# A change to a kernel

A Trainium2 kernel in raw Bass. Each change is traced through the code before it is run; then its result is given, and at the end why.

## The inputs

From the reference program:

~~~python
kernel_name = 'mk_recurrent_d1_jaxref_r4_8a5df0'
~~~

The reference program's inputs, by name, type and shape:

~~~text
L0_attn_hidden_states: float32 [8, 512, 512]
L0_attn_Wqkv_w: float32 [4096, 512]
L0_attn_Wqkv_b: float32 [4096]
L0_attn_lambda_q1: float32 [128]
L0_attn_lambda_k1: float32 [128]
L0_attn_lambda_q2: float32 [128]
L0_attn_lambda_k2: float32 [128]
L0_attn_subln_w: float32 [256]
L0_attn_out_w: float32 [512, 2048]
L0_attn_out_b: float32 [512]
L0_ffn_weight: float32 [512, 512]
L0_ffn_bias: float32 [512]
~~~

## The kernel

This version passes the check below. Parts that the changes do not touch are left out, as marked.

~~~python
import math
from collections import namedtuple
from contextlib import ExitStack
import concourse.bass as bass
from concourse import mybir
F32 = mybir.dt.float32
F16 = mybir.dt.float16
BF16 = mybir.dt.bfloat16
I32 = mybir.dt.int32
ALU = mybir.AluOpType
ACT = mybir.ActivationFunctionType
AX = mybir.AxisListType
MAX_REDUCE = bass.bass_isa.ReduceOp.max
P = 128
B, S, HID = 8, 512, 512
NT = S // P
NC = HID // P
G = 4
CH = 4096
D = 128
E = 2 * D
QC, KC, VC = 0, 16, 24
OC = 16
STEPS = 8
NS = G * STEPS
LAYER = 1
LAMBDA_INIT = 0.8 - 0.6 * math.exp(-0.3 * LAYER)
EPS = 1e-5
HID_ROOT = math.sqrt(HID) * 1.001
EXP_MASK = 0x7F800000
X_SCALE = 16.0
ON_SCALE = 2.0 ** 11
SQ_SCALE = 2.0 ** -4 / ON_SCALE
MASKED = -2.0 ** 126
BIG = 2.0 ** 127
AHEAD = 3
PH = 4 - AHEAD
ROUND = (22 << 23) + (1 << 22)
QUANT = 6
QLINKS = 5
QUANT_AT = {(s + ds, slot): [(k + a, op) for a, op in ops] for s, k in ((1, 0), (3, 2)) for ds, slot, ops in (
    (0, "maxima", [(0, 0), (0, 1), (0, 2), (0, 3)]),
    (0, "projected", [(0, 4), (0, 5), (1, 0), (1, 1), (1, 2), (1, 3)]),
    (1, "projected", [(1, 4), (1, 5)]))}
NORM_AT = {7: range(NT)}
X_STEP = 5
FFN_STEP = 20
W_STEP = STEPS
PROJ_AT = (0, 0, 1, 2, 3, 4, 6, 7)
PROJ = [("k", 0), ("k", 1), ("q", 0), ("q", 1), ("q", 2), ("q", 3), ("v", 0), ("v", 1)]
LAST_PIECES = [[(0, 1), (1, 2), (2, 3), (3, 4), (4, 6), (6, 9), (9, 12), (12, 16)], [(0, 16)]]
LAST_STEP = 3 * STEPS - 2
def schedule(has_prev, has_next):
    steps = [[] for _ in range(NS)]
    for g in (1, 2, 3):
        at = PROJ_AT if g < 3 else (0, 0, 1, 1, 2, 3, 3, 4)
        for s, (kind, j) in zip(at, PROJ):
            steps[(g - 1) * STEPS + s].append((kind, g, j))
    for k in range(NT):
        if has_prev:
            steps[2 * k + 1].append(("out", 0, k))
        first = FFN_STEP + k if has_next else LAST_STEP + 2 * k
        steps[first + 1].append(("ffn", 0, k))
    if has_next:
        last = 3 * STEPS
        for s, (kind, j) in zip(PROJ_AT, PROJ):
            steps[last + s].append((kind, 0, j))
    else:
        pieces = [(k, p) for k in range(NT - 2) for p in range(len(LAST_PIECES[k]))]
        for s, (k, p) in enumerate(pieces):
            steps[LAST_STEP + s].insert(0, ("last", p, k))
    return steps
PROLOGUE = [(kind, 0, j) for kind, j in PROJ]
X_SPLIT = {16: 0, 18: 1, 21: 2, 22: 3}
X_TURN = {21: (0, 1), 22: (2,), 23: (3,)}
Fill = namedtuple("Fill", "kind g j n hi v ffn gate out bank prev")
def plan():
    n = hi = v = ffn = 0
    used, held, bank = [-1, -1], None, 1
    rows = []
    for b in range(-1, B):
        steps = schedule(b > 0, b < B - 1) if b >= 0 else [PROLOGUE]
        for step in steps:
            row = []
            for kind, g, j in step:
                gate = 4 * b + j
                out = 4 * b + (j if kind == "last" else j - NT)
                bank = held if kind == "last" and g else 1 - (bank if held is None else held)
                row.append(Fill(kind, g, j, n, hi, v, ffn, gate, out, bank, used[bank]))
                if kind == "last":
                    held = bank if LAST_PIECES[j][g][1] < OC else None
                used[bank] = n
                n += 1
                hi += kind in ("q", "k")
                v += kind == "v"
                ffn += kind == "ffn"
            rows.append(row)
    end = []
    for k in (NT - 2, NT - 1):
        bank = 1 - bank
        end.append(Fill("out", 0, k, n, 0, 0, 0, 0, (B - 1) * NT + k, bank, used[bank]))
        used[bank] = n
        n += 1
    return rows[0], rows[1:], end
FIRST, PLAN, END = plan()
LAST_FFN = [-1] + [f.n for row in PLAN for f in row if f.kind == "ffn"]
assert len(FIRST) % 2 == 0
NSTEPS = B * NS
def place(n):
    return n // NS, n % NS // STEPS, n % STEPS, (n % STEPS // 2 + 1) * P
def fill_of(kind, b, g, j):
    rows = [FIRST, *PLAN]
    lo = max(0, b * NS + 1 - (NS // 4 if g == 0 and kind in ("q", "k", "v") else 0))
    for row in rows[lo:lo + NS + NS // 4]:
        for f in row:
            if (f.kind, f.g, f.j) == (kind, g, j):
                return f.n
    raise KeyError((kind, b, g, j))
WB = 2 * NC * G
OB = OC * HID // 512
SETUP_BANKS = 4
def setup_order():
    order = [("w", n) for n in range(8)]
    i = 0
    for n in range(8, WB):
        order.append(("w", n))
        if n % 3 == 2 and n >= 14:
            order.append(("fill", i))
            i += 1
    return order + [("fill", m) for m in range(i, len(PROLOGUE))] + [("scores", 0)] + [("o", n) for n in range(OB)] \
        + [("ahead", 0)]
def build(nc, x_d, wqkv_d, bqkv_d, lq1_d, lk1_d, lq2_d, lk2_d, sub_d, ow_d, ob_d, fw_d, fb_d, out_d):
# ... lines 133 to 135 left out
    with ctx:
        def sb(name, shape, dt):
            return ctx.enter_context(nc.sbuf_tensor(name, shape, dt))
        def sem(name):
            return ctx.enter_context(nc.semaphore(name))
        wqkv = sb("wqkv", [P, 2, NC, CH], F16)
        wout = sb("wout", [P, 2, OC, HID], F16)
        wffn = sb("wffn", [P, NC, HID], BF16)
        xT = sb("xT", [P, 2, NC, S], F16)
        heads = sb("heads", [P, 8192], F32)
        qkv = sb("qkv", [P, 8192], F32)
        oT = heads[:].bitcast(F16).rearrange("p (c s t) -> p c s t", s=2, c=OC)
        qkv16 = qkv[:].bitcast(F16).rearrange("p (u n) -> p u n", u=2)
        qT = [qkv16[:, u, 0:4096].rearrange("p (s c t) -> p s c t", s=2, c=4) for u in range(2)]
        kT = [qkv16[:, u, 4096:6144].rearrange("p (s c t) -> p s c t", s=2, c=2) for u in range(2)]
        vv = [qkv16[:, u, 6144:8192].rearrange("p (s k e) -> p s k e", s=2, k=NT) for u in range(2)]
        xin = sb("xin", [P, NT, HID], F32)
        aq = sb("aq", [P, NT, HID], BF16)
        aqT = sb("aqT", [P, NC, P], BF16)
        gate = sb("gate", [P, NT, HID], F32)
        pp = sb("pp", [P, S], F32)
        ph = sb("ph", [P, PH, 2 * S], F16)
        pT = sb("pT", [P, AHEAD, 2 * NT, P], F16)
        on = sb("on", [P, 2, 2, 2, P], F16)
        junk = sb("junk", [P, E], BF16)
        v32 = sb("v32", [P, 2, E], F32)
        res = sb("res", [P, HID], F32)
        xres = sb("xres", [P, HID], F32)
        ident = sb("ident", [P, P], F32)
        mask = sb("mask", [P, S], BF16)
        vbias = sb("vbias", [P, G, E], F32)
        obias = sb("obias", [P, HID], F32)
        fbias = sb("fbias", [P, HID], F32)
        bnat = v32[0:34, 0, 0:P]
        lam4, lam2 = pp, v32[:, 1, :]
        t2 = v32[:].rearrange("p a e -> p (a e)")
        xh = [t[:].bitcast(F16).rearrange("p (s h) -> p s h", s=2) for t in (res, xres)]
        spare = pT[:, 1, :, :].rearrange("p c t -> p (c t)").bitcast(F32)
        bT = spare[:, 0:34]
        babs, bgrp, bound = [spare[:, 64 + 32 * t:96 + 32 * t].rearrange("p (g c) -> p g c", g=G) for t in range(3)]
        amax = sb("amax", [P, G, 8], F32)
        scl = sb("scl", [P, G, 8], F32)
        bsc = sb("bsc", [P, G, 8], F32)
        ssc = sb("ssc", [P, 16], F32)
        small = sb("small", [P, 64], F32)
        neglam, sigma, cout = small[:, 0:1], small[:, 1:2], small[:, 2:3]
        eg = small[:, 4:8]
        subs = small[:, 8:10]
        minushalf = small[:, 10:11]
        eps = small[:, 11:12]
# ... lines 186 to 204 left out
        ps = ctx.enter_context(nc.psum_tensor("ps", [P, 8, 512], F32))
# ... lines 206 to 216 left out
        res_free = sem("res_free")
# ... lines 218 to 245 left out
        oT_done = [sem(f"oT_done{h}") for h in range(2)]
        fill_done = sem("fill_done")
        fill_hi = sem("fill_hi")
        fill_free = sem("fill_free")
# ... lines 250 to 252 left out
        tanh_one = sem("tanh_one")
        gate_done = sem("gate_done")
        gated = sem("gated")
        summed = sem("summed")
        stat1 = sem("stat1")
        stat2 = sem("stat2")
        veps = sem("veps")
        rstd_done = sem("rstd_done")
        centred = sem("centred")
        xn_done = sem("xn_done")
        xh_hi = sem("xh_hi")
        xh_lo = sem("xh_lo")
        xT_done = [sem(f"xT_done{u}") for u in range(2)]
        aT_done = sem("aT_done")
        wT_done = sem("wT_done")
        q_link = sem("q_link")
        step_done = sem("step_done")
        q_added = sem("q_added")
        round_done = sem("round_done")
        q_done = sem("q_done")
        block = ctx.enter_context(nc.Block())
        def wait(eng, s, value):
            if isinstance(value, int) and value <= 0:
                return
            eng.wait_ge(s, value)
        def slot(kind, n):
            t = n if kind == "w" else n + 4
            base = qkv if t < 8 else heads
            return base[:, (t % 8) * 1024:(t % 8 + 1) * 1024].rearrange("p (a n) -> p a n", a=2)
        def setup_bank(m):
            return ps[:, 4 + m % SETUP_BANKS, :]
        def tile_chunk(n):
            g, kind = n // 4, n % 4
            return [KC + 2 * g, QC + 4 * g, QC + 4 * g + 2, VC + 2 * g][kind]
        def chunk_of(kind, g, j):
            return {"q": QC + 4 * g, "k": KC + 2 * g, "v": VC + 2 * g}[kind] + j
        def scol(kind, g, j):
            return {"k": 0, "q": 2, "v": 6}[kind] + (j if kind != "v" else 0)
        def dst(kind, g, j, part):
            return (qT if kind == "q" else kT)[g % 2][:, part, j, :]
        @block.sync
        def _(sp):
            sp.dma_start(bnat[0:32, :], bqkv_d.rearrange("(c p) -> c p", p=P)).then_inc(ld_small, 16)
            sp.dma_start(bnat[32:34, :], sub_d.rearrange("(c p) -> c p", p=P)).then_inc(ld_small, 16)
            def load_w(n):
                c = tile_chunk(n)
                sp.dma_start(slot("w", n), wqkv_d[c * P:(c + 2) * P, :].rearrange("(a p) h -> p a h", p=P))\
                  .then_inc(ld_w[n], 16)
            sp.dma_start(xin[:], x_v[0]).then_inc(ld_x, 16)
            for n, v in enumerate((lq1_d, lk1_d, lq2_d, lk2_d)):
                sp.dma_start(lam4[:, n * D:(n + 1) * D], v.partition_broadcast(P)).then_inc(ld_lam, 16)
            for n in range(4):
                load_w(n)
            sp.dma_start(vbias[:].rearrange("p g e -> p (g e)"),
                         bqkv_d[VC * P:CH].partition_broadcast(P)).then_inc(ld_bias, 16)
            sp.dma_start(obias[:], ob_d.partition_broadcast(P)).then_inc(ld_bias, 16)
            sp.dma_start(fbias[:], fb_d.partition_broadcast(P)).then_inc(ld_bias, 16)
            def transpose_x(n):
                k = n % NT
                sp.wait_ge(xh_lo, n + 1)
                sp.dma_start_transpose(xT[:, :, :, k * P:(k + 1) * P].rearrange("p s a t -> p (s a) t"),
                                       xh[n % 2].rearrange("p s h -> p (s h)")).then_inc(xT_done[n % 2], 16)
            for k in range(NT):
                transpose_x(k)
            for n in range(4, 16):
                load_w(n)
            sp.dma_start(gate[:], fw_d.rearrange("(k p) h -> p k h", p=P)).then_inc(ld_fw, 16)
            for n in range(8):
                sp.wait_ge(su_sq, n // 4 + 2)
                sp.wait_ge(su_pe, 2 * (n + 5))
                nb, half = n // 2, n % 2
                sp.dma_start(slot("o", n), ow_d[nb * P:(nb + 1) * P, half * 1024:(half + 1) * 1024]
                             .rearrange("p (a n) -> p a n", a=2)).then_inc(ld_ow[n], 16)
            def transpose_p(n):
                w = place(n)[3]
                wait(sp, ph_lo, n + 1)
                wait(sp, pv_done, n - AHEAD + 1)
                sp.dma_start_transpose(pT[:, n % AHEAD, 0:2 * w // P, :], ph[:, n % PH, 0:2 * w])\
                  .then_inc(pT_done[n % AHEAD], 16)
            def transpose_o(n):
                b, g, r, _ = place(n)
                i, h = r // 2, r % 2
                wait(sp, on_lo, n + 1)
                if b and g == 0:
                    sp.wait_ge(fill_done, fill_of("out", b, 0, i) + 1)
                c = 4 * g + 2 * h
                sp.dma_start_transpose(oT[:, c:c + 2, :, i * P:(i + 1) * P].rearrange("p c s t -> p (c s) t"),
                                       on[:, h].rearrange("p c s t -> p (c s t)")).then_inc(oT_done[h], 16)
            def residual(b, k):
                sp.dma_start(xres[:], x_v[b, :, k, :]).then_inc(ld_res, 16)
            def store(b, k):
                sp.wait_ge(summed, b * NT + k + 1)
                sp.dma_start(out_v[b, :, k, :], res[:]).then_inc(res_free, 16)
            for n in range(AHEAD - 1):
                transpose_p(n)
            for n in range(NSTEPS):
                b, s = n // NS, n % NS
                if n + AHEAD - 1 < NSTEPS:
                    transpose_p(n + AHEAD - 1)
                if n == NSTEPS - 1:
                    store(b, 0)
                    residual(b, 1)
                if n:
                    transpose_o(n - 1)
                if s == X_STEP and b + 1 < B:
                    sp.wait_ge(q_done, b * NT + 2 * NT if b else NT)
                    sp.dma_start(xin[:], x_v[b + 1]).then_inc(ld_x, 16)
                if b == 0 and W_STEP < s <= W_STEP + NT:
                    k = s - W_STEP - 1
                    sp.wait_ge(q_done, NT + k + 1)
                    sp.dma_start_transpose(wffn[:, :, k * P:(k + 1) * P], gate[:, k, :].bitcast(BF16)[:, 0:HID])\
                      .then_inc(wT_done, 16)
                for k in X_TURN.get(s, ()) if b + 1 < B else ():
                    if k == 0:
                        sp.wait_ge(fill_done, fill_of("v", b, G - 1, 1) + 1)
                    transpose_x((b + 1) * NT + k)
                for f in PLAN[n + 1] if n + 1 < NSTEPS else ():
                    if f.kind == "ffn":
                        sp.wait_ge(q_done, b * NT + (NT if b else 0) + f.j + 1)
                        wait(sp, fill_done, LAST_FFN[f.gate] + 1)
                        sp.dma_start_transpose(aqT[:], aq[:, f.j, :]).then_inc(aT_done, 16)
                if s == 0 and b:
                    for u in range(2):
                        sp.wait_ge(xT_done[u], 16 * (b + 1) * NT // 2)
                    residual(b - 1, 0)
                if b and s in (3, 5, 7, 9):
                    store(b - 1, (s - 3) // 2)
                    if s < 9:
                        residual(b - 1, (s - 1) // 2)
                if b == B - 1 and s == LAST_STEP:
                    residual(b, 0)
            transpose_o(NSTEPS - 1)
            for k in range(1, NT):
                if k > 1:
                    residual(B - 1, k)
                store(B - 1, k)
            sp.wait_ge(res_free, 16 + 16 * B * NT)
        @block.tensor
        def _(pe):
            mm, tr = nc.tensor.matmul, nc.tensor.transpose
            def split3(out, pairs, start=True, stop=True):
                n = len(pairs)
                for j, ((ah, al), (bh, bl)) in enumerate(pairs):
                    mm(out, ah, bh, start=start and j == 0, stop=False)
                    mm(out, ah, bl, start=False, stop=False)
                    last = mm(out, al, bh, start=False, stop=stop and j == n - 1)
                return last
            def fill(f):
                kind, g, j = f.kind, f.g, f.j
                wait(pe, fill_free, f.prev + 1)
                bank = fbank[f.bank]
                if kind in ("q", "k"):
                    c = chunk_of(kind, g, j)
                    ch = slice(c * P, (c + 1) * P)
                    last = split3(bank, [((wqkv[:, 0, a, ch], wqkv[:, 1, a, ch]), (xT[:, 0, a, :], xT[:, 1, a, :]))
                                         for a in range(NC)])
                elif kind == "v":
                    c = chunk_of(kind, g, 0)
                    ch = slice(c * P, (c + 2) * P)
                    for half in range(2):
                        tok = slice((2 * j + half) * P, (2 * j + half + 1) * P)
                        last = split3(bank[:, half * E:(half + 1) * E],
                                      [((xT[:, 0, a, tok], xT[:, 1, a, tok]), (wqkv[:, 0, a, ch], wqkv[:, 1, a, ch]))
                                       for a in range(NC)])
                elif kind == "ffn":
                    for a in range(NC):
                        last = mm(bank, aqT[:, a, :], wffn[:, a, :], start=a == 0, stop=a == NC - 1)
                else:
                    tok = slice(j * P, (j + 1) * P)
                    pairs = [((oT[:, c, 0, tok], oT[:, c, 1, tok]), (wout[:, 0, c, :], wout[:, 1, c, :]))
                             for c in range(OC)]
                    first, end = LAST_PIECES[j][g] if kind == "last" else (0, OC)
                    heads_in = f.out // NT * (G * NT) + j + 1
                    if first < OC - 4:
                        for h in range(2):
                            pe.wait_ge(oT_done[h], 16 * (heads_in + (G - 2) * NT))
                        last = split3(bank, pairs[first:min(end, OC - 4)], start=first == 0, stop=False)
                    if end == OC:
                        for h in range(2):
                            pe.wait_ge(oT_done[h], 16 * (heads_in + (G - 1) * NT))
                        last = split3(bank, pairs[OC - 4:], start=False)
                last.then_inc(fill_done, 1)
            def scores(n):
                b, g, r, w = place(n)
                i, h = r // 2, r % 2
                if r < 2 and n >= 2:
                    pe.wait_ge(fill_free, fill_of("q", b, g, 2 * h + 1) + 1)
                wait(pe, ph_lo, n - 1)
                for m in range(2):
                    q, k = qT[g % 2], kT[g % 2]
                    tok = slice(i * P, w)
                    out = sc_ps[n % 2][:, m, 0:w]
                    qh, ql = q[:, 0, 2 * h + m, tok], q[:, 1, 2 * h + m, tok]
                    mm(out, qh, k[:, 0, m, 0:w], start=True, stop=False)
                    mm(out, qh, k[:, 1, m, 0:w], start=False, stop=False)
                    last = mm(out, ql, k[:, 0, m, 0:w], start=False, stop=True)
                last.then_inc(scores_done, 1)
            def attend(n):
                b, g, r, w = place(n)
                i, u, t = r // 2, n % 2, n % AHEAD
                if r in (0, 4):
                    pe.wait_ge(v_lo, 8 * b + 2 * g + (1 if r == 0 else 2))
                pe.wait_ge(pT_done[t], 16 * (n // AHEAD + 1))
                wait(pe, on_lo, n - 1)
                v = vv[g % 2]
                split3(o_ps[u], [((pT[:, t, k, :], pT[:, t, i + 1 + k, :]), (v[:, 0, k, :], v[:, 1, k, :]))
                                 for k in range(i + 1)]).then_inc(pv_done, 1)
            pe.wait_ge(consts, 10)
            pe.wait_ge(ld_small, 32)
            tr(ps[:, 7, 0:34], bnat, ident[0:34, 0:34]).then_inc(su_bT, 1)
            pe.wait_ge(su_link, 1)
            for kind, n in setup_order():
                if kind == "fill":
                    if n == 0:
                        for u in range(2):
                            pe.wait_ge(xT_done[u], 16 * NT // 2)
                        pe.wait_ge(su_free, 8)
                    fill(FIRST[n])
                    continue
                if kind == "scores":
                    pe.wait_ge(fill_free, len(PROLOGUE) - 4)
                    scores(0)
                    continue
                if kind == "ahead":
                    pe.wait_ge(su_free, WB + OB)
                    pe.wait_ge(fill_free, len(PROLOGUE) - 2)
                    for a in range(1, AHEAD):
                        scores(a)
                    continue
                m = n + (WB if kind == "o" else 0)
                pe.wait_ge((ld_w if kind == "w" else ld_ow)[n // 2], 16)
                wait(pe, su_free, m - (SETUP_BANKS - 1))
                for c in range(4):
                    last = tr(setup_bank(m)[:, c * P:(c + 1) * P], slot(kind, n // 2)[:, n % 2, c * P:(c + 1) * P], ident[:])
                last.then_inc(su_pe, 1)
            for n in range(NSTEPS):
                b, s = n // NS, n % NS
                if n + AHEAD < NSTEPS:
                    scores(n + AHEAD)
                for f in PLAN[n]:
                    if f.kind == "k" and f.g == 0 and f.j == 0:
                        for u in range(2):
                            pe.wait_ge(xT_done[u], 16 * (b + 2) * NT // 2)
                    elif f.kind == "ffn":
                        pe.wait_ge(wT_done, 16 * NT)
                        pe.wait_ge(aT_done, 16 * (f.gate + 1))
                    fill(f)
                attend(n)
            for f in END:
                fill(f)
        @block.scalar
        def _(act):
            run = nc.scalar.activation
            act.wait_ge(su_req, 1)
            run(lamv[:, 2:4], lamv[:, 0:2], ACT.Exp).then_inc(su_exp, 1)
            def square(n):
                t, a = n // 2, n % 2
                act.wait_ge(ld_w[t], 16)
                c, col = tile_chunk(t) + a, 2 * (t % 4) + a
                ins = run(wqkv[:, 0, :, c * P:(c + 1) * P], slot("w", t)[:, a, :].rearrange("p (a n) -> p a n", a=NC),
                          ACT.Square, accum_out=amax[:, t // 4, col:col + 1])
                if n % 8 == 7:
                    ins.then_inc(su_sq, 1)
            def w_high(n):
                t, a = n // 2, n % 2
                act.wait_ge(su_scale, t // 4 + 1)
                act.wait_ge(su_pe, n + 1)
                c, col = tile_chunk(t) + a, 2 * (t % 4) + a
                run(wqkv[:, 0, :, c * P:(c + 1) * P], setup_bank(n).rearrange("p (a n) -> p a n", a=NC),
                    ACT.Copy, scale=scl[:, t // 4, col:col + 1]).then_inc(su_hi, 1)
            def o_square(t):
                act.wait_ge(ld_ow[t], 16)
                nb, c0 = t // 2, t % 2 * 8
                ins = run(wout[:, 0, c0:c0 + 8, nb * P:(nb + 1) * P],
                          slot("o", t).rearrange("p a (c n) -> p (a c) n", n=P), ACT.Square,
                          accum_out=oamax[:, t:t + 1])
                if t == 7:
                    ins.then_inc(su_sq, 1)
            def o_high(n):
                act.wait_ge(su_scale, G + 1)
                act.wait_ge(su_pe, WB + n + 1)
                nb, c0 = n // 4, n % 4 * 4
                v = setup_bank(WB + n).rearrange("p (c e n) -> p e c n", c=2, e=2)
                w = wout[:, 0, c0:c0 + 4, nb * P:(nb + 1) * P].rearrange("p (c e) n -> p e c n", e=2)
                for e in range(2):
                    last = run(w[:, e], v[:, e], ACT.Copy, scale=subs[:, e:e + 1])
                last.then_inc(su_hi, 1)
            def fill(f):
                kind, g, j, n = f.kind, f.g, f.j, f.n
                bank = fbank[f.bank]
                if kind in ("q", "k"):
                    act.wait_ge(fill_done, n + 1)
                    run(dst(kind, g, j, 0), bank, ACT.Identity, bias=bsc[:, g, scol(kind, g, j):scol(kind, g, j) + 1])\
                        .then_inc(fill_hi, 1)
                elif kind == "v":
                    act.wait_ge(fill_free, n + 1)
                    run(vv[g % 2][:, 0, 2 * j:2 * j + 2, :], v32[:], ACT.Copy).then_inc(v_hi, 1)
                elif kind == "ffn":
                    act.wait_ge(fill_free, n + 1)
                    wait(act, gate_done, f.gate)
                    wait(act, v_lo, f.v)
                    run(t2, gate[:, j, :], ACT.Tanh, scale=0.5).then_inc(tanh_done, 1)
            def exps(n):
                u, w = n % 2, place(n)[3]
                wait(act, eps_done, n - 5)
                for a, m in enumerate((1, 0)):
                    act.wait_ge(max_done, 2 * n + a + 1)
                    sc = sc_ps[u][:, m, 0:w]
                    if m == 0:
                        wait(act, comb_done, n)
                    run(sc if m else pp[:, 0:w], sc, ACT.Exp, bias=ebias[:, u, m:m + 1], scale=-1.0,
                        accum_out=psum_l[:, n % 6, m:m + 1]).then_inc(exp_done, 1)
            def p_hi(n):
                u, w = n % 2, place(n)[3]
                act.wait_ge(comb_done, n + 1)
                if n >= PH:
                    act.wait_ge(pT_done[(n - PH) % AHEAD], 16 * ((n - PH) // AHEAD + 1))
                run(ph[:, n % PH, 0:w], sc_ps[u][:, 1, 0:w], ACT.Copy, scale=sigma).then_inc(ph_hi, 1)
            def square_o(n):
                act.wait_ge(pv_done, n + 1)
                run(junk[:], o_ps[n % 2], ACT.Square, scale=SQ_SCALE, accum_out=sumsq[:, n % 2:n % 2 + 1])\
                    .then_inc(sq_done, 1)
            def normalised(n):
                h = n % 2
                act.wait_ge(norm_done, n + 1)
                wait(act, oT_done[h], 16 * (n // 2))
                run(on[:, h, :, 0, :], o_ps[h].rearrange("p (c t) -> p c t", c=2), ACT.Copy,
                    scale=norm[:, n % 6, 1:2]).then_inc(on_hi, 1)
            def x_hi(n):
                act.wait_ge(xn_done, n + 1)
                if n >= 2:
                    act.wait_ge(xT_done[n % 2], 16 * (n // 2))
                if n % NT == 0 and n:
                    act.wait_ge(res_free, 16 + 16 * (n - NT))
                    act.wait_ge(q_done, 2 * NT)
                run(xh[n % 2][:, 0, :], xin[:, n % NT, :], ACT.Copy, scale=X_SCALE).then_inc(xh_hi, 1)
            for n in range(4):
                square(n)
            for k in range(NT):
                x_hi(k)
            for n in range(4, 8):
                square(n)
            for kind, n in setup_order():
                if kind == "fill":
                    fill(FIRST[n])
                elif kind == "w":
                    if n >= WB - 8:
                        o_square(n - (WB - 8))
# ... lines 601 to 612 left out
            def layer_norm(k, n):
                act.wait_ge(centred, n + 1)
                run(xin[:, k, :], xin[:, k, :], ACT.Identity, scale=rstd[:, n % NT, 1:2], bias=rstd[:, n % NT, 2:3])\
                    .then_inc(xn_done, 1)
            for n in range(NSTEPS):
                b, s = n // NS, n % NS
                late = n and any(f.kind == "out" for f in PLAN[n - 1])
                if n and not late:
                    square_o(n - 1)
                if n + AHEAD - 1 < NSTEPS:
                    p_hi(n + AHEAD - 1)
                if late:
# ... lines 625 to 638 left out
        def _(dve):
            ts, tt, stt = nc.vector.tensor_scalar, nc.vector.tensor_tensor, nc.vector.scalar_tensor_tensor
            links = [0]
            def link(ins):
                links[0] += 1
                ins.then_inc(su_link, 1)
                dve.wait_ge(su_link, links[0])
            def power_scale(out, value, power, done=None):
                link(ts(value, value, 2.0 ** -30, None, ALU.max))
                link(ts(value.bitcast(I32), value.bitcast(I32), EXP_MASK, None, ALU.bitwise_and))
                last = ts(out.bitcast(I32), value.bitcast(I32), -1.0, float((254 + power) << 23), ALU.mult, ALU.add)
                if done is not None:
                    last.then_inc(done, 1)
                    last = nc.vector.memset(apart, 0.0)
                link(last)
            def quantise(op, src, q1, q2, out, n):
                def blk(v):
                    return v.rearrange("p (a n) -> p a n", n=32)
                def wide(v):
                    return v.unsqueeze(2).broadcast_to([P, 16, 32])
                bits, base = am[:].bitcast(I32), n * QLINKS
                if op == 0:
                    wait(dve, round_done, n)
                    ts(q1.bitcast(I32), src.bitcast(I32), EXP_MASK, None, ALU.bitwise_and).then_inc(q_link, 1)
                elif op == 1:
                    nc.vector.tensor_reduce(out=am[:, 0, :], in_=blk(src), axis=AX.X, op=ALU.max,
                                            apply_absolute_value=True).then_inc(q_link, 1)
                elif op == 2:
                    wait(dve, q_link, base + 2)
                    ts(bits[:, 1, :], bits[:, 0, :], EXP_MASK, None, ALU.bitwise_and).then_inc(q_link, 1)
                    wait(dve, q_link, base + 3)
                    ts(bits[:, 2, :], bits[:, 1, :], float(ROUND - (2 << 23)), None, ALU.add).then_inc(q_link, 1)
                elif op == 3:
                    wait(dve, q_link, base + 4)
# ... lines 673 to 678 left out
                else:
                    wait(dve, q_link, base + 5)
                    stt(out=blk(out), in0=wide(am[:, 1, :]), scalar=-1.5, in1=blk(q2), op0=ALU.mult,
                        op1=ALU.max).then_inc(q_done, 1)
            dve.wait_ge(su_bT, 1)
            link(nc.vector.tensor_copy(bT, ps[:, 7, 0:34]))
# ... lines 685 to 706 left out
            def w_low(n):
                t, a = n // 2, n % 2
                dve.wait_ge(su_hi, n + 1)
                c, col = tile_chunk(t) + a, 2 * (t % 4) + a
                stt(out=wqkv[:, 1, :, c * P:(c + 1) * P], in0=setup_bank(n).rearrange("p (a n) -> p a n", a=NC),
                    scalar=scl[:, t // 4, col:col + 1], in1=wqkv[:, 0, :, c * P:(c + 1) * P],
                    op0=ALU.mult, op1=ALU.subtract).then_inc(su_free, 1)
            def o_bound():
                dve.wait_ge(su_sq, G + 1)
                nc.vector.tensor_reduce(out=otmp[:, 1:2], in_=bT[:, 32:34], axis=AX.X, op=ALU.max,
                                        apply_absolute_value=True)
                nc.vector.tensor_reduce(out=otmp[:, 0:1], in_=oamax[:, 0:8], axis=AX.X, op=ALU.max).then_inc(su_req, 1)
            def o_scales():
                dve.wait_ge(su_red, G + 1)
                link(tt(otmp[:, 4:5], otmp[:, 2:3], otmp[:, 3:4], ALU.mult))
                power_scale(otmp[:, 5:6], otmp[:, 4:5], 14)
                ts(subs, bT[:, 32:34], otmp[:, 5:6], 1.0 - LAMBDA_INIT, ALU.mult, ALU.mult).then_inc(su_scale, 1)
                link(nc.vector.reciprocal(otmp[:, 6:7], otmp[:, 5:6]))
                ts(obias[:], obias[:], 0.5, None, ALU.mult)
                link(ts(cout, otmp[:, 6:7], 0.5 / ON_SCALE, None, ALU.mult))
            def o_low(n):
                dve.wait_ge(su_hi, WB + n + 1)
                nb, c0 = n // 4, n % 4 * 4
                v = setup_bank(WB + n).rearrange("p (c e n) -> p e c n", c=2, e=2)
                w = [wout[:, part, c0:c0 + 4, nb * P:(nb + 1) * P].rearrange("p (c e) n -> p e c n", e=2)
                     for part in range(2)]
                for e in range(2):
                    last = stt(out=w[1][:, e], in0=v[:, e], scalar=subs[:, e:e + 1], in1=w[0][:, e],
                               op0=ALU.mult, op1=ALU.subtract)
                last.then_inc(su_free, 1)
# ... lines 737 to 743 left out
            def lambdas():
                dve.wait_ge(su_exp, 1)
                link(tt(lamv[:, 4:5], lamv[:, 2:3], lamv[:, 3:4], ALU.subtract))
                link(ts(lamv[:, 5:6], lamv[:, 4:5], LAMBDA_INIT, None, ALU.add))
                link(ts(neglam, lamv[:, 5:6], -1.0, None, ALU.mult))
                link(tt(lamv[:, 6:7], lamv[:, 5:6], neglam, ALU.max))
                link(ts(lamv[:, 7:8], lamv[:, 6:7], float(S), 1.0, ALU.mult, ALU.add))
                power_scale(sigma, lamv[:, 7:8], 14)
            def layer_norm(k, n, loaded):
                wait(dve, xn_done, n - NT + 1)
                if k == 0:
                    wait(dve, ld_x, loaded)
                nc.vector.bn_stats(stats[:, n % NT, :], xin[:, k, :]).then_inc(stat1, 1)
                wait(dve, stat1, n + 1)
                nc.vector.memset(apart, 0.0)
                nc.vector.bn_aggr(mv[:, n % NT, :], stats[:, n % NT, :]).then_inc(stat2, 1)
            def quantise_x(b, k, op):
                if (k, op) == (0, 0):
                    wait(dve, v_lo, STEPS * b + 2)
                    wait(dve, gate_done, b * NT)
                quantise(op, xin[:, k, :], t2 if b else res[:], xin[:, k, :], aq[:, k, :], b * NT + k + (NT if b else 0))
            def quantise_w(k, op):
                if (k, op) == (0, 0):
                    dve.wait_ge(ld_fw, 16)
                quantise(op, gate[:, k, :], res[:], xres[:], gate[:, k, :].bitcast(BF16)[:, 0:HID], NT + k)
            def fill(f):
                kind, g, j, n = f.kind, f.g, f.j, f.n
                bank = fbank[f.bank]
                if kind in ("q", "k"):
                    dve.wait_ge(fill_hi, f.hi + 1)
                    c = scol(kind, g, j)
                    stt(out=dst(kind, g, j, 1), in0=bank, scalar=bsc[:, g, c:c + 1], in1=dst(kind, g, j, 0),
                        op0=ALU.add, op1=ALU.subtract).then_inc(fill_free, 1)
                elif kind == "v":
                    dve.wait_ge(fill_done, n + 1)
                    wait(dve, v_lo, f.v)
                    wait(dve, gate_done, f.ffn)
                    tt(v32[:], bank.rearrange("p (a e) -> p a e", a=2),
                       vbias[:, g, :].unsqueeze(1).broadcast_to([P, 2, E]), ALU.add).then_inc(fill_free, 1)
                elif kind == "ffn":
                    dve.wait_ge(fill_done, n + 1)
                    wait(dve, gated, f.gate - NT + 1)
                    tt(gate[:, j, :], bank, fbias[:], ALU.add).then_inc(fill_free, 1)
                elif kind == "last" and LAST_PIECES[j][g][1] < OC:
                    dve.wait_ge(fill_done, n + 1)
                    nc.vector.memset(apart, 0.0).then_inc(fill_free, 1)
                else:
                    dve.wait_ge(fill_done, n + 1)
                    dve.wait_ge(res_free, 16 * (f.out + 1))
                    stt(out=res[:], in0=bank, scalar=cout, in1=obias[:], op0=ALU.mult, op1=ALU.add)\
                        .then_inc(fill_free, 1)
            def maxima(n, m):
                b, g, r, w = place(n)
                u = n % 2
                dve.wait_ge(scores_done, n + 1)
                c = 4 * g + 2 * (r % 2) + m
                sc = sc_ps[u][:, m, 0:w]
                nc.vector.tensor_tensor_reduce(sc, sc, mask[:, S - w:S], ssc[:, c:c + 1], BIG, ALU.add, ALU.min,
                                               ebias[:, u, m:m + 1]).then_inc(max_done, 1)
            def combine(n):
                u, w = n % 2, place(n)[3]
                dve.wait_ge(coef_done, n + 1)
                stt(out=sc_ps[u][:, 1, 0:w], in0=sc_ps[u][:, 1, 0:w], scalar=coef[:, u:u + 1], in1=pp[:, 0:w],
                    op0=ALU.mult, op1=ALU.add).then_inc(comb_done, 1)
            def p_lo(n):
                u, w = n % 2, place(n)[3]
                dve.wait_ge(ph_hi, n + 1)
                stt(out=ph[:, n % PH, w:2 * w], in0=sc_ps[u][:, 1, 0:w], scalar=sigma, in1=ph[:, n % PH, 0:w],
                    op0=ALU.mult, op1=ALU.subtract).then_inc(ph_lo, 1)
            def normalised_lo(n):
                h = n % 2
                dve.wait_ge(on_hi, n + 1)
                stt(out=on[:, h, :, 1, :], in0=o_ps[h].rearrange("p (c t) -> p c t", c=2),
                    scalar=norm[:, n % 6, 1:2], in1=on[:, h, :, 0, :], op0=ALU.mult, op1=ALU.subtract)\
                    .then_inc(on_lo, 1)
            for k in range(NT):
                layer_norm(k, k, 16)
                if k == 0:
                    lambdas()
                dve.wait_ge(rstd_done, k + 1)
                ts(xin[:, k, :], xin[:, k, :], mv[:, k, 0:1], rstd[:, k, 1:2], ALU.subtract, ALU.mult)\
                    .then_inc(xn_done, 1)
            def x_lo(n):
                dve.wait_ge(xh_hi, n + 1)
                stt(out=xh[n % 2][:, 1, :], in0=xin[:, n % NT, :], scalar=X_SCALE, in1=xh[n % 2][:, 0, :],
                    op0=ALU.mult, op1=ALU.subtract).then_inc(xh_lo, 1)
            for k in range(NT):
                x_lo(k)
            dve.wait_ge(ld_bias, 48)
            dve.wait_ge(res_free, 16)
            for kind, n in setup_order():
                if kind == "fill":
                    fill(FIRST[n])
                    if n == len(PROLOGUE) - 2:
                        o_bound()
                elif kind == "scores":
                    maxima(0, 1)
# ... lines 841 to 855 left out
            def prepare(b, s, slot):
                for k, op in QUANT_AT.get((s, slot), ()):
                    quantise_x(b, k, op)
                if b == 0 and W_STEP <= s < W_STEP + NT:
                    for op in range(4) if slot == "maxima" else range(4, QUANT):
                        quantise_w(s - W_STEP, op)
                for k in NORM_AT.get(s, ()) if slot == "projected" and b + 1 < B else ():
                    layer_norm(k, (b + 1) * NT + k, (b + 2) * 16)
            for n in range(NSTEPS):
                b, s = n // NS, n % NS
                late = [f for f in PLAN[n - 1] if f.kind == "out"] if n else []
                if n + AHEAD - 1 < NSTEPS:
                    combine(n + AHEAD - 1)
                if n + AHEAD < NSTEPS and not late:
# ... lines 870 to 891 left out
        def _(pool):
# ... lines 893 to 901 left out
            for v, value in ((eps, EPS), (minushalf, -0.5), (half, 0.5), (root_hid, HID_ROOT), (one, 1.0), (minusone, -1.0)):
                nc.gpsimd.memset(v, value).then_inc(consts, 1)
            nc.gpsimd.memset(res[:], 0.0).then_inc(res_free, 16)
            pool.wait_ge(consts, 10)
            def round_off(src, q1, q2, n):
                wait(pool, step_done, n + 1)
                pt(q2, src, q1, ALU.add).then_inc(q_added, 1)
                wait(pool, q_added, n + 1)
                pt(q2, q2, q1, ALU.subtract).then_inc(round_done, 1)
            def root(n):
                m, r = mv[:, n % NT, :], rstd[:, n % NT, :]
                wait(pool, stat2, n + 1)
                pt(r[:, 0:1], m[:, 1:2], eps, ALU.add).then_inc(veps, 1)
                wait(pool, veps, n + 1)
                pt(r[:, 1:2], r[:, 0:1], minushalf, ALU.pow).then_inc(rstd_done, 1)
                wait(pool, rstd_done, n + 1)
                nc.gpsimd.tensor_scalar(r[:, 2:3], m[:, 0:1], r[:, 1:2], minusone, ALU.mult, ALU.mult).then_inc(centred, 1)
            links = [0]
            def link(ins):
                links[0] += 1
                ins.then_inc(su_pool, 1)
                pool.wait_ge(su_pool, links[0])
            def bounds(g):
                b = bound[:, g, :]
                pool.wait_ge(su_sq, g + 1)
                pool.wait_ge(su_req, 1)
                link(pt(b, amax[:, g, :], half.broadcast_to([P, 8]), ALU.pow))
                link(pt(b, b, root_hid.broadcast_to([P, 8]), ALU.mult))
                link(pt(b, b, babs[:, g, :], ALU.add))
                nc.gpsimd.partition_all_reduce(amax[:, g, :], b, P, MAX_REDUCE).then_inc(su_red, 1)
# ... lines 932 to 936 left out
            def round_x(b, k):
                round_off(xin[:, k, :], t2 if b else res[:], xin[:, k, :], b * NT + k + (NT if b else 0))
            def v_low(g, j, nv):
                pool.wait_ge(v_hi, nv + 1)
                pt(vv[g % 2][:, 1, 2 * j:2 * j + 2, :], v32[:], vv[g % 2][:, 0, 2 * j:2 * j + 2, :],
                   ALU.subtract).then_inc(v_lo, 1)
# ... lines 943 to 947 left out
            def gating(f):
                pool.wait_ge(tanh_done, f.gate + 1)
                pt(t2, t2, one.broadcast_to([P, HID]), ALU.add).then_inc(tanh_one, 1)
                pool.wait_ge(tanh_one, f.gate + 1)
                pt(gate[:, f.j, :], t2, gate[:, f.j, :], ALU.mult).then_inc(gate_done, 1)
            def finish(f):
                pool.wait_ge(fill_free, f.n + 1)
                pt(res[:], res[:], gate[:, f.j, :], ALU.mult).then_inc(gated, 1)
                pool.wait_ge(gated, f.out + 1)
                pool.wait_ge(ld_res, (f.out + 1) * 16)
                pt(res[:], res[:], xres[:], ALU.add).then_inc(summed, 1)
            def eps_of(n):
                g = place(n)[1]
                l1, l2, nr = psum_l[:, n % 6, 0:1], psum_l[:, n % 6, 1:2], norm[:, n % 6, :]
                pool.wait_ge(exp_done, 2 * n + 2)
                pt(recip[:], l2, minusone, ALU.pow).then_inc(recip_done, 1)
                pool.wait_ge(recip_done, n + 1)
                nc.gpsimd.tensor_scalar(coef[:, n % 2:n % 2 + 1], recip[:], l1, neglam, ALU.mult, ALU.mult)\
                  .then_inc(coef_done, 1)
                wait(pool, on_lo, n - 5)
                nc.gpsimd.tensor_scalar(nr[:, 0:1], l1, l1, eg[:, g:g + 1], ALU.mult, ALU.mult).then_inc(eps_done, 1)
            def norm_of(n):
                nr = norm[:, n % 6, :]
                pool.wait_ge(sq_done, n + 1)
                pool.wait_ge(eps_done, n + 1)
                pt(var[:], nr[:, 0:1], sumsq[:, n % 2:n % 2 + 1], ALU.add).then_inc(var_done, 1)
                pool.wait_ge(var_done, n + 1)
                pt(nr[:, 1:2], var[:], minushalf, ALU.pow).then_inc(norm_done, 1)
# ... lines 976 to 1003 left out
_INS = ["L0_attn_hidden_states", "L0_attn_Wqkv_w", "L0_attn_Wqkv_b", "L0_attn_lambda_q1", "L0_attn_lambda_k1",
        "L0_attn_lambda_q2", "L0_attn_lambda_k2", "L0_attn_subln_w", "L0_attn_out_w", "L0_attn_out_b",
        "L0_ffn_weight", "L0_ffn_bias"]
def kernel(**inputs):
# ... lines 1008 to 1013 left out
    for name in _INS:
        a = _np.ascontiguousarray(inputs[name])
        arrays[f"in_{name}"] = a
        args.append(nc.dram_tensor(f"in_{name}", a.shape, _mybir.dt.from_np(a.dtype), kind="ExternalInput").ap())
    args.append(nc.dram_tensor("out_x", (B, S, HID), F32, kind="ExternalOutput").ap())
# ... lines 1019 to 1022 left out
~~~

## The check

Each version is built for the chip and then run in the instruction-level simulator with its race detector on. The run must end, and the outputs must be finite and agree with the reference within bounds. A version can fail by a data race, a semaphore race, a deadlock, NaN or inf, wrong values, a read of memory that it has not written, or a refusal by the build. The simulator fills memory that was never written with NaN and refuses most reads of bytes that still belong to an earlier tile.

## Change 1, to the kernel above

~~~diff
--- before.py
+++ after.py
@@ -38,14 +38,14 @@
 ROUND = (22 << 23) + (1 << 22)
 QUANT = 6
 QLINKS = 5
+W_STEP = 5
+X_STEP = 5
+FFN_STEP = 10
 QUANT_AT = {(s + ds, slot): [(k + a, op) for a, op in ops] for s, k in ((1, 0), (3, 2)) for ds, slot, ops in (
     (0, "maxima", [(0, 0), (0, 1), (0, 2), (0, 3)]),
     (0, "projected", [(0, 4), (0, 5), (1, 0), (1, 1), (1, 2), (1, 3)]),
     (1, "projected", [(1, 4), (1, 5)]))}
 NORM_AT = {7: range(NT)}
-X_STEP = 5
-FFN_STEP = 20
-W_STEP = STEPS
 PROJ_AT = (0, 0, 1, 2, 3, 4, 6, 7)
 PROJ = [("k", 0), ("k", 1), ("q", 0), ("q", 1), ("q", 2), ("q", 3), ("v", 0), ("v", 1)]
 LAST_PIECES = [[(0, 1), (1, 2), (2, 3), (3, 4), (4, 6), (6, 9), (9, 12), (12, 16)], [(0, 16)]]
@@ -53,14 +53,13 @@
 def schedule(has_prev, has_next):
     steps = [[] for _ in range(NS)]
     for g in (1, 2, 3):
-        at = PROJ_AT if g < 3 else (0, 0, 1, 1, 2, 3, 3, 4)
+        at = (None, PROJ_AT, PROJ_AT[:6] + (7, 8), (0, 1, 1, 2, 3, 3, 4, 5))[g]
         for s, (kind, j) in zip(at, PROJ):
             steps[(g - 1) * STEPS + s].append((kind, g, j))
     for k in range(NT):
         if has_prev:
             steps[2 * k + 1].append(("out", 0, k))
-        first = FFN_STEP + k if has_next else LAST_STEP + 2 * k
-        steps[first + 1].append(("ffn", 0, k))
+        steps[FFN_STEP + k].append(("ffn", 0, k))
     if has_next:
         last = 3 * STEPS
         for s, (kind, j) in zip(PROJ_AT, PROJ):
@@ -71,8 +70,8 @@
             steps[LAST_STEP + s].insert(0, ("last", p, k))
     return steps
 PROLOGUE = [(kind, 0, j) for kind, j in PROJ]
-X_SPLIT = {16: 0, 18: 1, 21: 2, 22: 3}
-X_TURN = {21: (0, 1), 22: (2,), 23: (3,)}
+X_SPLIT = {15: 0, 17: 1, 18: 2, 19: 3}
+X_TURN = {21: (0, 1), 22: (2, 3)}
 Fill = namedtuple("Fill", "kind g j n hi v ffn gate out bank prev")
 def plan():
     n = hi = v = ffn = 0
@@ -103,7 +102,6 @@
         n += 1
     return rows[0], rows[1:], end
 FIRST, PLAN, END = plan()
-LAST_FFN = [-1] + [f.n for row in PLAN for f in row if f.kind == "ffn"]
 assert len(FIRST) % 2 == 0
 NSTEPS = B * NS
 def place(n):
@@ -151,7 +149,6 @@
         vv = [qkv16[:, u, 6144:8192].rearrange("p (s k e) -> p s k e", s=2, k=NT) for u in range(2)]
         xin = sb("xin", [P, NT, HID], F32)
         aq = sb("aq", [P, NT, HID], BF16)
-        aqT = sb("aqT", [P, NC, P], BF16)
         gate = sb("gate", [P, NT, HID], F32)
         pp = sb("pp", [P, S], F32)
         ph = sb("ph", [P, PH, 2 * S], F16)
@@ -169,7 +166,10 @@
         bnat = v32[0:34, 0, 0:P]
         lam4, lam2 = pp, v32[:, 1, :]
         t2 = v32[:].rearrange("p a e -> p (a e)")
+        aqT = [t[:].bitcast(BF16)[:, u * HID:(u + 1) * HID].rearrange("p (a t) -> p a t", a=NC)
+               for t in (xres, res) for u in range(2)]
         xh = [t[:].bitcast(F16).rearrange("p (s h) -> p s h", s=2) for t in (res, xres)]
+        xh += [aq[:, 2 * u:2 * u + 2, :].bitcast(F16) for u in range(2)]
         spare = pT[:, 1, :, :].rearrange("p c t -> p (c t)").bitcast(F32)
         bT = spare[:, 0:34]
         babs, bgrp, bound = [spare[:, 64 + 32 * t:96 + 32 * t].rearrange("p (g c) -> p g c", g=G) for t in range(3)]
@@ -262,8 +262,8 @@
         xn_done = sem("xn_done")
         xh_hi = sem("xh_hi")
         xh_lo = sem("xh_lo")
-        xT_done = [sem(f"xT_done{u}") for u in range(2)]
-        aT_done = sem("aT_done")
+        xT_done = [sem(f"xT_done{k}") for k in range(NT)]
+        aT_done = [sem(f"aT_done{k}") for k in range(NT)]
         wT_done = sem("wT_done")
         q_link = sem("q_link")
         step_done = sem("step_done")
@@ -311,7 +311,7 @@
                 k = n % NT
                 sp.wait_ge(xh_lo, n + 1)
                 sp.dma_start_transpose(xT[:, :, :, k * P:(k + 1) * P].rearrange("p s a t -> p (s a) t"),
-                                       xh[n % 2].rearrange("p s h -> p (s h)")).then_inc(xT_done[n % 2], 16)
+                                       xh[k].rearrange("p s h -> p (s h)")).then_inc(xT_done[k], 16)
             for k in range(NT):
                 transpose_x(k)
             for n in range(4, 16):
@@ -352,8 +352,6 @@
                 if n == NSTEPS - 1:
                     store(b, 0)
                     residual(b, 1)
-                if n:
-                    transpose_o(n - 1)
                 if s == X_STEP and b + 1 < B:
                     sp.wait_ge(q_done, b * NT + 2 * NT if b else NT)
                     sp.dma_start(xin[:], x_v[b + 1]).then_inc(ld_x, 16)
@@ -363,17 +361,10 @@
                     sp.dma_start_transpose(wffn[:, :, k * P:(k + 1) * P], gate[:, k, :].bitcast(BF16)[:, 0:HID])\
                       .then_inc(wT_done, 16)
                 for k in X_TURN.get(s, ()) if b + 1 < B else ():
-                    if k == 0:
-                        sp.wait_ge(fill_done, fill_of("v", b, G - 1, 1) + 1)
+                    sp.wait_ge(fill_done, fill_of("v", b, G - 1, k // 2) + 1)
                     transpose_x((b + 1) * NT + k)
-                for f in PLAN[n + 1] if n + 1 < NSTEPS else ():
-                    if f.kind == "ffn":
-                        sp.wait_ge(q_done, b * NT + (NT if b else 0) + f.j + 1)
-                        wait(sp, fill_done, LAST_FFN[f.gate] + 1)
-                        sp.dma_start_transpose(aqT[:], aq[:, f.j, :]).then_inc(aT_done, 16)
                 if s == 0 and b:
-                    for u in range(2):
-                        sp.wait_ge(xT_done[u], 16 * (b + 1) * NT // 2)
+                    sp.wait_ge(xT_done[1], 16 * (b + 1))
                     residual(b - 1, 0)
                 if b and s in (3, 5, 7, 9):
                     store(b - 1, (s - 3) // 2)
@@ -381,6 +372,18 @@
                         residual(b - 1, (s - 1) // 2)
                 if b == B - 1 and s == LAST_STEP:
                     residual(b, 0)
+                for k in {FFN_STEP - 1: (0, 1), FFN_STEP: (2, 3)}.get(s, ()):
+                    if k == 0:
+                        sp.wait_ge(q_done, (b + 1) * NT + (NT if b else 0))
+                    if k == 2:
+                        sp.wait_ge(res_free, 16 + 16 * b * NT)
+                    sp.dma_start_transpose(aqT[k], aq[:, k, :]).then_inc(aT_done[k], 16)
+                if b and s < STEPS and s % 2:
+                    continue
+                if b and 0 < s <= STEPS:
+                    transpose_o(n - 2)
+                if n:
+                    transpose_o(n - 1)
             transpose_o(NSTEPS - 1)
             for k in range(1, NT):
                 if k > 1:
@@ -416,7 +419,7 @@
                                        for a in range(NC)])
                 elif kind == "ffn":
                     for a in range(NC):
-                        last = mm(bank, aqT[:, a, :], wffn[:, a, :], start=a == 0, stop=a == NC - 1)
+                        last = mm(bank, aqT[j][:, a, :], wffn[:, a, :], start=a == 0, stop=a == NC - 1)
                 else:
                     tok = slice(j * P, (j + 1) * P)
                     pairs = [((oT[:, c, 0, tok], oT[:, c, 1, tok]), (wout[:, 0, c, :], wout[:, 1, c, :]))
@@ -464,8 +467,8 @@
             for kind, n in setup_order():
                 if kind == "fill":
                     if n == 0:
-                        for u in range(2):
-                            pe.wait_ge(xT_done[u], 16 * NT // 2)
+                        for k in range(NT):
+                            pe.wait_ge(xT_done[k], 16)
                         pe.wait_ge(su_free, 8)
                     fill(FIRST[n])
                     continue
@@ -491,11 +494,11 @@
                     scores(n + AHEAD)
                 for f in PLAN[n]:
                     if f.kind == "k" and f.g == 0 and f.j == 0:
-                        for u in range(2):
-                            pe.wait_ge(xT_done[u], 16 * (b + 2) * NT // 2)
+                        for k in range(NT):
+                            pe.wait_ge(xT_done[k], 16 * (b + 2))
                     elif f.kind == "ffn":
                         pe.wait_ge(wT_done, 16 * NT)
-                        pe.wait_ge(aT_done, 16 * (f.gate + 1))
+                        pe.wait_ge(aT_done[f.j], 16 * (b + 1))
                     fill(f)
                 attend(n)
             for f in END:
@@ -580,12 +583,10 @@
                     scale=norm[:, n % 6, 1:2]).then_inc(on_hi, 1)
             def x_hi(n):
                 act.wait_ge(xn_done, n + 1)
-                if n >= 2:
-                    act.wait_ge(xT_done[n % 2], 16 * (n // 2))
                 if n % NT == 0 and n:
                     act.wait_ge(res_free, 16 + 16 * (n - NT))
                     act.wait_ge(q_done, 2 * NT)
-                run(xh[n % 2][:, 0, :], xin[:, n % NT, :], ACT.Copy, scale=X_SCALE).then_inc(xh_hi, 1)
+                run(xh[n % NT][:, 0, :], xin[:, n % NT, :], ACT.Copy, scale=X_SCALE).then_inc(xh_hi, 1)
             for n in range(4):
                 square(n)
             for k in range(NT):
@@ -825,7 +826,7 @@
                     .then_inc(xn_done, 1)
             def x_lo(n):
                 dve.wait_ge(xh_hi, n + 1)
-                stt(out=xh[n % 2][:, 1, :], in0=xin[:, n % NT, :], scalar=X_SCALE, in1=xh[n % 2][:, 0, :],
+                stt(out=xh[n % NT][:, 1, :], in0=xin[:, n % NT, :], scalar=X_SCALE, in1=xh[n % NT][:, 0, :],
                     op0=ALU.mult, op1=ALU.subtract).then_inc(xh_lo, 1)
             for k in range(NT):
                 x_lo(k)
~~~

### Trace

1. Hunks in order.
- Constants: `W_STEP` 8→5, `FFN_STEP` 20→10, `X_STEP` stays 5.
- `schedule`: group 2 uses offsets (0,0,1,2,3,4,7,8), group 3 uses (0,1,1,2,3,3,4,5). "ffn" sits in rows 10..13 of every batch, the last one included.
- `X_SPLIT` and `X_TURN` change; `LAST_FFN` goes.
- `aqT` becomes four BF16 views: 0,1 in `xres`, 2,3 in `res`. `xh` gains two views in `aq`.
- `xT_done` and `aT_done` become one semaphore per k.
- SP: `transpose_o` moves to the end of the step, paired on even steps for b>0; the aqT transposes move to s=9 and s=10.
- PE: waits and `aqT[j]`.
- ACT and DVE: `xh[n % NT]`, and the `xT_done` wait of `x_hi` goes.

2. Views. `res` is [128,512] F32, so BF16 [128,1024]; each half is 512 wide and becomes [128,4,128], the old `aqT` shape. `aq[:, 2u:2u+2, :]` as F16 is [128,2,512], the shape of the older `xh`. Starts are multiples of 1024 bytes. The operands are as legal as before, and space shrinks.

3. Could weight quantisation at steps 5..8 collide with x quantisation or with the `res`/`xres` users? In batch 0, `QUANT_AT` covers steps 1..4: k=0,1 end at step 2 and k=2,3 at step 4, so indices 0..3 precede `NT + k` = 4..7 on DVE and `q_link` bases stay in order. `res` and `xres` held xh[0], xh[1]; PE waits for `xT_done[k]` ≥ 16 before the first fill, and DVE waits for those fills. SP turns the weights at s=6..9 with `q_done` ≥ 5..8. Ordered.

4. Batch 0 at s=9: does aqT[0] overwrite `xres` while `q2` is in use? The weight block comes earlier in the same SP step: `sp.wait_ge(q_done, NT + k + 1)` with k=3 gives 8, the last op of the last weight tile, which comes after Pool's rounding. That line also covers `res` at s=10. The x wait is `q_done` ≥ 4, already met.

5. Batch b≥1. Residuals go into `xres` at s=0,3,5,7 and stores run at s=3,5,7,9. At s=9 `store(b-1, 3)` waits `summed` ≥ 4b, so Pool has read `xres`; the aqT[0], aqT[1] transposes follow it. For `res`, k=2 waits `res_free` ≥ 16+16·4b, which is the memset plus every store through batch b-1. The `q_done` wait for b=1 is 8+4 = 12: four x, four w, four x. Correct.

6. After PE reads aqT, who overwrites `res`, `xres` and `aq`? `x_hi` at steps 15, 17, 18, 19. The ffn matmuls are in rows 10..13. ACT's own ffn fill waits `fill_free, n + 1`, hence DVE's `fill_done`, hence the matmul, which waited `aT_done[f.j]` ≥ 16(b+1). So both the reads of aqT and the DMA reads of `aq` precede `x_hi`, provided ACT takes row 13 before step 15; the ACT loop is partly left out. In the last batch, `residual(b, 0)` at s=22 follows `transpose_p(24)`, whose `pv_done` ≥ 22 comes after row 11 on PE, and matmuls complete in program order per the Trainium skill's TensorE page.

7. Is the removed `xT_done` wait in `x_hi` needed? Each slot is now used once a batch. The transpose of the previous use is awaited by PE at row 24 (`xT_done[k]` ≥ 16(b+2)), whose fill ACT and DVE consume before the next batch. In the prologue the four slots are distinct. `quantise_x` writing `aq` in steps 1..4 also comes after those fills. SP's `residual(b-1, 0)` needs only xh[1], and waits `xT_done[1]` ≥ 16(b+1). Closed.

8. `xT` overwrite: k=0,1 at s=21 wait for group 3's v j=0 (row 20), k=2,3 at s=22 for v j=1 (row 21). v j reads tokens 2j and 2j+1 only; all q/k fills end in row 19. Ordered by `fill_of("v", b, G - 1, k // 2) + 1`.

9. `transpose_o`, b≥1: s=0 issues the previous batch's 31; s=2 issues 0,1; s=4 issues 2,3; s=6 issues 4,5; s=8 issues 6,7; s=9 issues 8. None is lost. Does a postponed one block ACT? `normalised(2)` needs oT_done[0] of item 0, issued at SP step 2; `normalised(3)` needs item 1, also step 2; `normalised(4)` needs item 2, step 4. Item 1 needs only `on_lo` ≥ its own count. At s=3 `store(b-1, 0)` depends on the out fill of row 1, on Pool and on the s=0 residual, none of which waits for a later SP step. No cycle appears. Two transposes on one `oT_done[h]` are never both in flight, since `normalised(n)` waits for n-2.

10. The `oT` overwrite: items 0,1 wait for out 0 (row 1), 2,3 for out 1 (row 3), up to out 3 (row 7) at s=8. Group 1 follows on SP, after that.

11. New schedule. Group 2: q1 in row 10, q3 in row 12; `scores(16)` is issued at step 13 and `scores(17)` at 14. v j=0 in row 15 is needed by `attend(16)`, j=1 in row 16 by `attend(20)`. Group 3: q1 in row 18 for step 21, q3 in row 19 for step 22, v j=0 in row 20 for `attend(24)`, j=1 in row 21 for `attend(28)`. Slot reuse: group 2 overwrites group 0's q/k from row 8, whose last scores were issued at step 4; vv[0] at row 15 comes after `attend(7)`. Group 3's k in row 16 follows group 1's last scores, step 12; its v in row 20 follows `attend(15)`. Margins are thinner but positive, and `v_lo` guards the tightest.

12. `v32`/`t2`: ffn rows 10..13 lie between v rows 7 and 15. Tanh waits `v_lo, f.v`, DVE's v waits `gate_done, f.ffn`; both come from `plan`, so they follow the new order. `gate` in batch 0 holds weights, and PE waits `wT_done` ≥ 64 before the ffn fill that lets DVE overwrite it. In rows 1, 3, 5, 7 "out" stays last in its row, so `fill_free` keeps its order.

13. Could step 7 of batch 0 deadlock? DVE there runs `quantise_w(2)` and then `layer_norm`. If Pool ran `root` before the rounding of that step, Pool would wait for `stat2` while DVE waited for `round_done`. Pool's loop is left out, so its order is not settled by printed lines. DVE's `prepare` puts rounding work before the norms. This stays the one open risk.

14. Weighing: the riskiest new access is the aqT transpose into `res` and `xres`; it is closed by `store`'s `summed` wait, `res_free` ≥ 16+16·b·NT and `q_done` ≥ 8 in batch 0. Reuse by `x_hi` is closed by ACT's `fill_free` wait. No printed line gives a fault; the remaining doubt is the unseen Pool order of step 13. The forecast is a pass.

Verdict before the run: it passes the check (chance of passing: 82 in 100).

### Result

The version passed the check. It also gave the right result on a Trainium2 chip.

## Why change 1 passed

A near version failed with a semaphore race:

~~~text
SemaphoreRace: SP (I-179) increments semaphore 183:aT_done0 from 16 to 32 and is not ordered after PE (I-2477)'s wait for it >= 16, which can be met by SP (I-171) (incremented it to 16) and also by this update: on hardware the wait may pass after either.
~~~

From that version to this one (the hunks that bear on the fault; 8 others are left out):

~~~diff
--- before.py
+++ after.py
@@ -262,6 +263,6 @@
         xh_hi = sem("xh_hi")
         xh_lo = sem("xh_lo")
-        xT_done = [sem(f"xT_done{u}") for u in range(2)]
-        aT_done = [sem(f"aT_done{u}") for u in range(2)]
+        xT_done = [sem(f"xT_done{k}") for k in range(NT)]
+        aT_done = [sem(f"aT_done{k}") for k in range(NT)]
         wT_done = sem("wT_done")
         q_link = sem("q_link")
@@ -379,5 +378,5 @@
                     if k == 2:
                         sp.wait_ge(res_free, 16 + 16 * b * NT)
-                    sp.dma_start_transpose(aqT[k], aq[:, k, :]).then_inc(aT_done[k % 2], 16)
+                    sp.dma_start_transpose(aqT[k], aq[:, k, :]).then_inc(aT_done[k], 16)
                 if b and s < STEPS and s % 2:
                     continue
@@ -496,9 +495,9 @@
                 for f in PLAN[n]:
                     if f.kind == "k" and f.g == 0 and f.j == 0:
-                        for u in range(2):
-                            pe.wait_ge(xT_done[u], 16 * (b + 2) * NT // 2)
+                        for k in range(NT):
+                            pe.wait_ge(xT_done[k], 16 * (b + 2))
                     elif f.kind == "ffn":
                         pe.wait_ge(wT_done, 16 * NT)
-                        pe.wait_ge(aT_done[f.j % 2], 16 * (f.gate // 2 + 1))
+                        pe.wait_ge(aT_done[f.j], 16 * (b + 1))
                     fill(f)
                 attend(n)
~~~

The fragile place is the completion semaphore of the aqT transposes. SP issues k=0,1 at s=9 and k=2,3 at s=10. The near version used `aT_done[k % 2]`, so k=2 raised `aT_done0` from 16 to 32 while PE's wait for 16, meant for k=0, could still be pending. The message names that pair: I-179 against the wait I-2477, which I-171 was to meet. The printed code orders the increment neither after that wait nor after I-171's increment, since SP waits for no `aT_done`: at s=10 SP's `wait(sp, pv_done, n - AHEAD + 1)` inside `transpose_p(n + AHEAD - 1)` proves only that attend(9) is done, while PE waits in row 10.

Here `.then_inc(aT_done[k], 16)` and `pe.wait_ge(aT_done[f.j], 16 * (b + 1))` leave one increment per semaphore per batch. The next comes a batch later, when the same `pv_done` wait covers rows 10 to 13 of the previous batch.

The rule that decides lies behind the message: an increment that could also meet a wait must be ordered after it, or after the increments that the wait counts. The Trainium skill's DMA page gives the chip's reason: with two DMAs in flight on one semaphore, early engine completions of the second can fill the count of the first. The buffers themselves are kept by `summed`, `res_free` and `q_done`.

The trace in hindsight. The forecast was right. Steps 4 to 6 decided it, closing the reuse of `res`, `xres` and `aq`, but no step asked whether two aqT transposes can be in flight on one semaphore. Step 6 quotes `aT_done[f.j]` without testing the order of the next increment; step 9 made that test for `oT_done` alone.

Step 9 is false: "Item 1 needs only `on_lo` ≥ its own count". For b≥1 and g=0 it also waits `fill_done` for out 0, as step 10 says; no cycle follows.

Step 6 rested on the left-out ACT loop and step 13 on Pool's left-out order. The pass settles that neither deadlocked or raced in the simulator, and the chip run gave the right result.

To carry over. When transposes are issued ahead of their consumer, check each completion semaphore: the next DMA that increments it and that the consumer's earlier wait does not count must be ordered after that wait or after the increments which it counts, or have a semaphore of its own.
